# A change to a kernel

A Trainium2 kernel in raw Bass. Each change is traced through the code before it is run; then its result is given, and at the end why.

## The inputs

The reference program's inputs, by name, type and shape:

~~~text
L0_attn_x: float32 [2, 2048, 256]
L0_attn_means: float32 [8, 256]
L0_attn_prompt_weight: float32 [16, 256]
L0_attn_x_proj_weight: float32 [64, 256]
L0_attn_dt_projs_weight: float32 [256, 32]
L0_attn_dt_projs_bias: float32 [256]
L0_attn_A_logs: float32 [256, 16]
L0_attn_Ds: float32 [256]
L0_ffn_w_gate: float32 [256, 8]
L0_ffn_w1: float32 [8, 256, 512]
L0_ffn_w3: float32 [8, 256, 512]
L0_ffn_w2: float32 [8, 512, 256]
~~~

## The kernel

This version passes the check below. Parts that the changes do not touch are left out, as marked.

~~~python
from contextlib import ExitStack
import concourse.bass as bass
from concourse import mybir
F32 = mybir.dt.float32
U32 = mybir.dt.uint32
I32 = mybir.dt.int32
ALU = mybir.AluOpType
ACT = mybir.ActivationFunctionType
AX = mybir.AxisListType.X
P = 128
BATCH, LEN, D = 2, 2048, 256
TOK = BATCH * LEN
NT = TOK // P
KC = D // P
NB = 8
NS, DTR = 16, 32
NX = DTR + 2 * NS
E, H = 8, 512
HC = H // P
ROWW = D + 1
FT = (2 * TOK) // P + E - 1
FTP = FT + 1
CH = 512
NCH = TOK // CH
CPB = LEN // CH
TPC = CH // P
DG = 32
G = D // DG
NH = 4
RING = 4
SPI = G
SCAN_STEPS = (3, 4, 6, 7)
# ... lines 33 to 42 stand in the diff
    with ExitStack() as ctx:
        def sb(name, shape, dt=F32):
            return ctx.enter_context(nc.sbuf_tensor(name, shape, dt))
        def sem(name):
            return ctx.enter_context(nc.semaphore(name))
        def dram(name, shape):
            return nc.dram_tensor(name, shape, F32, kind="Internal").ap()
        xs_d = dram("xs_d", [TOK, D + 1])
# ... lines 51 to 68 stand in the diff
        whole = spare[:, 256:320].bitcast(I32)
        posf2 = spare[:, 320:384]
        prf = spare[:, 384:448].rearrange("p (a t) -> p a t", a=2)
        idp1 = spare[:, 448:480]
# ... lines 73 to 75 left out
        row = w2x[:, :].rearrange("p (t c) -> p t c", c=ROWW)
# ... lines 77 to 80 left out
        ids = sb("ids", [P, NT], U32)
        state = sb("state", [P, G * NH])
        keep = sb("keep", [P, NCH + 1])
# ... lines 84 to 95 stand in the diff
        ye = pool[:, 2560:3072].rearrange("p (s c) -> p s c", s=2)
        flat = ring[:, :, :, :].rearrange("p a b c -> p (a b c)")
# ... lines 98 to 105 left out
        ut = [v.rearrange("p (k c) -> p k c", k=KC) for v in (pool[:, 1032:2056], flat[:, 1032:2056], flat[:, 6144:7168])]
# ... lines 107 to 115 left out
        xin = ring[:, :, :, :].rearrange("p a b c -> p (a b c)").rearrange("p (t c) -> p t c", c=D)
        tmp = bc[:, :, :, :, :].rearrange("p a b c d -> p (a b c d)")
        room = [[tmp, 0, 2 * 2 * NH * CH], [late, 0, 4096]]
        def cut(n, parts=P):
            r = room[0] if room[0][1] + n <= room[0][2] else room[1]
            a = r[1]
            r[1] += n
            assert r[1] <= r[2]
            return r[0][0:parts, a:a + n]
# ... lines 125 to 131 stand in the diff
        lgT = cut(P)
        nat = cut(D * 3 + 64)
# ... lines 134 to 159 left out
        ct = cut(NB)
# ... lines 161 to 163 left out
        jt = cut(FTP, 1)
        ge = cut(FTP * NB, 1).rearrange("p (j k) -> p j k", k=NB)
        etf = cut(FTP, 1)
# ... lines 167 to 174 left out
        mrec = nat[0:NB, 3 * D + 1:3 * D + 2]
        pnat = cut(D, NS)
        xpnat = cut(D, NX)
# ... lines 178 to 184 stand in the diff
        fa = [ps("fa0", 512), ps("fa1", 512)]
        fb = [ps("fb0", 512), ps("fb1", 512)]
        pd = fb[1]
        pt = ps("pt", 512)
        py = ps("py", 512)
        pz = py
        rows_ps = [(fa[0][:, :], fb[0][:, :]), (pb[:, 0:512], pb[:, 512:1024])]
        x_ps = [fa[1][:, 0:CH // 2], fa[1][:, CH // 2:CH]]
# ... lines 193 to 209 stand in the diff
            eng.sem_inc(S["passed"], 1)
        def unit_index(chunk, g):
            return chunk * G + g
        def expert_turn(c, s):
            scans = len([m for m in SCAN_STEPS if m <= s])
            if isinstance(c, int) and c == 0:
                return s
            return c * (SPI + TPC) + (s + scans - TPC)
# ... lines 218 to 222 left out
        def landed(turn):
            return (turn + 2) * 16
        @block.sync
        def _(sp):
# ... lines 227 to 229 left out
            with sp.Fori(1, NCH // 2) as i:
                for h in range(2):
                    sp.wait_ge(x_sem[h], 16 * i)
                    apart(sp)
                    sp.dma_start(xin[:, bass.ds(8 * i + 4 * h, TPC), :],
                                 x_v[bass.ds(2 * i + h, 1), :, :, :].rearrange("o p j d -> (o p) j d")).then_inc(x_sem[h], 16)
# ... lines 236 to 242 stand in the diff
            xn_v = xn_d[0:TOK, :].rearrange("(q j p) d -> q p j d", p=P, j=TPC)
            for q in range(NCH):
                sp.wait_ge(S[f"ln_rows{q % 2}"], TPC * (q // 2 + 1))
                sp.dma_start(xn_v[q], row[:, TPC * q:TPC * q + TPC, 0:D]).then_inc(S["xn_put"], 16)
            xs_v = xs_d.rearrange("(q j p) c -> q p j c", p=P, j=TPC)
            def load_sorted(c):
                sp.wait_ge(S[f"xs_put{c // CPB}"], 16 * NT // BATCH)
                if c >= 2:
# ... lines 251 to 262 stand in the diff
                    sp.dma_start(dd_d[D * c + P * h:D * c + P * h + P, :],
                                 prep[c % 2]["dd"][h].rearrange("p k c -> p (k c)")).then_inc(S[f"dd_put{c % 2}{h}"], 16)
            def store_bc(c):
                sp.wait_ge(S["pr_xd"], c + 1)
# ... lines 267 to 272 stand in the diff
                    apart(sp)
                    sp.wait_ge(S["du_put"], unit_index(c, g) - 1)
                apart(sp)
# ... lines 276 to 278 left out
            def load_bc(c, parity, quarters=range(P // DG)):
                for q in quarters:
                    for r in range(2):
                        n = r * NS + NH * q
                        src = bc_d[bass.ds(c, 1), n:n + NH, :].rearrange("o n c -> o (n c)").to_broadcast([DG, NH * CH])
                        sp.dma_start(bc[DG * q:DG * q + DG, parity, r, :, :] if isinstance(parity, int) else
                                     bc[DG * q:DG * q + DG, bass.ds(parity, 1), r, :, :], src).then_inc(S["bc_in"], 16)
# ... lines 286 to 315 stand in the diff
                    load_bc(0, 0, [c - 2])
                if c == 3:
                    for h in range(KC):
# ... lines 319 to 335 stand in the diff
                        load_dd(c, s)
                    if s == 3:
                        if not isinstance(c, int):
                            sp.wait_ge(S["hc_done"], G * c)
                            apart(sp)
                        sp.wait_ge(S["bc_in"], 128 * (c + 1))
# ... lines 342 to 364 stand in the diff
            po.memset(ident[:, :], 0.0).then_inc(S["pool_step"], 1)
            po.memset(fold[:, :], 0.0).then_inc(S["pool_step"], 1)
            po.memset(tri, 1.0).then_inc(S["pool_step"], 1)
            po.wait_ge(S["pool_step"], 3)
# ... lines 369 to 392 left out
            po.wait_ge(S["ln_rows1"], NT // 2)
            po.wait_ge(S["pad_ready"], 1)
            po.dma_start(out[TOK:TOK + P, :], pad).then_inc(S["added"], 16)
            po.wait_ge(S["pos_ready"], 1)
            po.wait_ge(S["ln_rows0"], NT // 2)
# ... lines 398 to 430 stand in the diff
                    apart(po)
                po.wait_ge(S["added"], landed(turn - 1))
                apart(po)
                po.indirect_dma_start(out[:, :], bass.IndirectOffsetOnAxis(ap=meta.bitcast(U32)[:, slot, 0:1], axis=0),
                                      ye[:, parity, :], None, compute_op=ALU.add).then_inc(S["added"], 16)
            def add_scan(turn, c, n):
                po.wait_ge(S["yb_done"], c + 1)
                if not isinstance(c, int):
                    apart(po)
                po.wait_ge(S["added"], landed(turn - 1))
                apart(po)
                po.indirect_dma_start(out[:, :], bass.IndirectOffsetOnAxis(ap=idb[:, n:n + 1], axis=0), yb[:, n, :], None,
                                      compute_op=ALU.add).then_inc(S["added"], 16)
# ... lines 444 to 450 stand in the diff
                    for half in range(2):
                        states = slice(NH // 2 * half, NH // 2 * (half + 1))
                        c_rows = bc[:, 0, 1, states, :].rearrange("p n c -> p (n c)") if isinstance(c, int) else \
# ... lines 454 to 461 stand in the diff
            with po.Fori(1, NCH) as c:
# ... lines 463 to 470 stand in the diff
            po.wait_ge(S["added"], landed(REST_TURN + len(REST_ADDS) - 1))
        @block.scalar
        def _(ac):
            for group, name in ((((mnat, means_in), (pnat, prompt_in), (xpnat, xproj_in),
                                  (dtnat, dtw_in.rearrange("(k p) r -> p k r", p=P)),
# ... lines 476 to 482 stand in the diff
                for dst, src in group:
                    ac.dma_start(dst, src).then_inc(S[name], 16)
            ac.wait_ge(S["const_in"], 16 * CONST_LOADS)
            ac.wait_ge(S["norm_sq"], 1)
# ... lines 487 to 516 left out
            ac.wait_ge(S["const2_in"], 16 * CONST2_LOADS)
            ac.activation(aneg[:, :], aneg[:, :], ACT.Exp).then_inc(S["aneg_exp"], 1)
            def take_u(c):
                ac.wait_ge(S["pr_tr"], c + 1)
# ... lines 521 to 526 stand in the diff
                xd = prep[c % 2]["xd"]
                ac.wait_ge(S["pr_x"], c + 1)
                if c >= 2:
                    ac.wait_ge(S[f"bc_put{c % 2}"], 32 * (c // 2))
                    for h in range(KC):
                        ac.wait_ge(S[f"pr_dp{h}"], c - 1)
                ac.copy(xd, x_ps[c % 2]).then_inc(S["pr_xd"], 1)
# ... lines 534 to 549 left out
            def exps(c, g):
# ... lines 551 to 558 left out
                for n in range(NH):
                    ins = ac.activation(ring[:, g % RING, n, :], dd[:, g % 2, 0, :], ACT.Exp,
                                        scale=aneg[:, NH * g + n:NH * g + n + 1])
# ... lines 562 to 574 left out
            def hand_over(c):
# ... lines 576 to 579 left out
                ac.copy(yb[:, :, :].rearrange("p t c -> p (t c)"), ya[:, :, :].rearrange("p t c -> p (t c)")).then_inc(S["yb_done"], 1)
            def take_sum(c, g):
                u = unit_index(c, g)
                ac.wait_ge(S["sum_done"], u + 1)
# ... lines 584 to 602 stand in the diff
                ac.copy(xt[:, parity, :], bank[:, 0:D]).then_inc(S["xt_done"], 1)
            def tanh(j, parity):
                ac.wait_ge(S["a_done"], j + 1)
                ac.activation(sg[:, parity, :], fa[parity][:, :], ACT.Tanh, scale=0.5).then_inc(S["tanh_done"], 1)
# ... lines 607 to 665 left out
        def _(ve):
            chained = [0]
            def link(ins, base=0):
                chained[0] += 1
                ins.then_inc(S["chain"], 1)
# ... lines 671 to 677 stand in the diff
            link(ve.memset(keep[:, :], 1.0))
            ve.memset(keep[:, CPB:CPB + 1], 0.0).then_inc(S["dve_const"], 1)
            ve.wait_ge(S["const_in"], 16 * CONST_LOADS)
            ve.tensor_tensor_reduce(mjunk, mnat, mnat, 1.0, 0.0, ALU.mult, ALU.add, msum).then_inc(S["norm_sq"], 1)
# ... lines 682 to 687 left out
            with ve.Fori(0, NCH // 2) as i:
                base = i * LN_LINKS
                q8 = 2 * TPC * i
                for h in range(2):
                    ve.wait_ge(x_sem[h], 16 * (i + 1))
                    for t in range(TPC * h, TPC * h + TPC):
                        ins = ve.bn_stats(stats[:, t, :], xin[:, bass.ds(q8 + t, 1), :].rearrange("p o d -> p (o d)"))
                link(ins, base)
                apart(ve)
                for t in range(2 * TPC):
                    ins = ve.bn_aggr(mv[:, t, :], stats[:, t, :])
# ... lines 699 to 710 left out
                for t in range(TPC):
                    ve.tensor_scalar(row[:, bass.ds(q8 + t, 1), 0:D].rearrange("p o d -> p (o d)"),
                                     xin[:, bass.ds(q8 + t, 1), :].rearrange("p o d -> p (o d)"),
                                     mv[:, t, 0:1], rs[:, t:t + 1], ALU.subtract, ALU.mult).then_inc(S["ln_rows0"], 1)
            assert chained[0] - before_ln == LN_LINKS
# ... lines 716 to 734 stand in the diff
            def over_t(v):
                return v.rearrange("p (o k) -> p o k", o=1).to_broadcast([P, NT, NB])
# ... lines 737 to 754 left out
            half = NT * NB
# ... lines 756 to 795 left out
            for a, onehot in enumerate((o1, o2)):
                link(ve.tensor_tensor(eq, adr[:, 1, :, :], onehot, ALU.mult))
                link(ve.tensor_reduce(posf2[:, NT * a:NT * a + NT], eq, AX, ALU.add))
            link(ve.tensor_copy(whole, posf2))
            link(ve.tensor_scalar(whole, whole, P.bit_length() - 1, None, ALU.arith_shift_right))
# ... lines 801 to 811 stand in the diff
                link(ve.tensor_reduce(one, lo2, AX, ALU.add))
                link(ve.tensor_tensor(per_chunk[:, :].rearrange("p (b c) -> p b c", b=BATCH),
                                      one.rearrange("p (b o) -> p b o", o=1).to_broadcast([NB, BATCH, CPB]),
                                      c512.rearrange("p (b c) -> p b c", b=BATCH), ALU.subtract))
            def cluster_rows(c):
                if c >= 2:
                    ve.wait_ge(S["pr_x"], c - 1)
                if c:
                    ve.wait_ge(S["pr_os"], c)
# ... lines 821 to 842 stand in the diff
                ve.wait_ge(S["inv_step"], NGRP)
                link(ve.tensor_scalar(tab[:, :, 1], inv[:, 0, :], 0.0, padid, ALU.is_equal, ALU.mult))
                link(ve.scalar_tensor_tensor(tab.bitcast(U32)[:, :, 0], inv[:, 0, :], -1.0, tab[:, :, 1], ALU.add, ALU.add))
                ve.tensor_copy(tab[:, :, 1], inv[:, 1, :]).then_inc(S["tab_ready"], 1)
# ... lines 847 to 849 left out
            def prepare(c):
# ... lines 851 to 853 left out
                for h in range(KC):
                    ve.wait_ge(S["pr_ab"], KC * c + h + 1)
                    if c >= 2:
                        ve.wait_ge(S[f"dd_put{c % 2}{h}"], 16 * (c // 2))
                    ve.tensor_scalar(buf["dd"][h][:, 0, :], delta_ps[h][:, :], dtb[:, h:h + 1], 0.0, ALU.add,
# ... lines 859 to 867 stand in the diff
                    ve.wait_ge(S["pr_ln"], n + 1)
                    ve.wait_ge(S["pr_re"], n + 1)
                    ve.tensor_tensor(delta, delta, buf["el"][h], ALU.add).then_inc(S["pr_de"], 1)
# ... lines 871 to 873 left out
            def unit(c, g, parity):
                u = unit_index(c, g)
                ve.wait_ge(S["du_put"], u + 1)
                for half2 in range(2):
# ... lines 878 to 887 left out
                    for m in range(2):
                        n = 2 * half2 + m
                        r = ring[:, g % RING, n, :]
                        ve.tensor_tensor_scan(r, r, pb[:, CH * m:CH * m + CH], state[:, NH * g + n:NH * g + n + 1],
                                              ALU.mult, ALU.add).then_inc(S["scan_done"], 1)
                ve.wait_ge(S["scan_done"], 4 * u + 4)
                go_on = keep[:, c + 1:c + 2] if isinstance(c, int) else keep[:, bass.ds(c + 1, 1)]
# ... lines 895 to 907 stand in the diff
                s = sg[:, parity, :]
                ve.scalar_tensor_tensor(s, s, 1.0, fa[parity][:, :], ALU.add, ALU.mult).then_inc(S["s1_done"], 1)
                ve.wait_ge(S["s1_done"], j + 1)
                ve.wait_ge(S["b_done"], j + 1)
                ve.scalar_tensor_tensor(s, s, 0.5, fb[0][:, :], ALU.mult, ALU.mult).then_inc(S["silu_done"], 1)
# ... lines 913 to 924 left out
        def _(pe):
# ... lines 926 to 928 left out
            for k in range(KC):
# ... lines 930 to 934 left out
                for at in (0, NX):
                    ins = pe.matmul(pt[at:at + DTR, 192 + P * k:192 + P * k + P], dtnat[:, k, :], ident[:, :], start=True,
# ... lines 937 to 939 left out
            for k in range(KC):
                ins = pe.matmul(py[0:NB, 0:NS], mT[:, k, :], pT[:, k, :], start=(k == 0), stop=(k == KC - 1))
            ins.then_inc(S["ln_mm"], 2)
            pe.wait_ge(S["cp_ready"], 1)
            def turn_tokens(q):
# ... lines 945 to 947 left out
                for t in range(TPC):
                    pe.wait_ge(S[f"ln_rows{h}"], TPC * (q // 2) + t + 1)
                    for k, dst in enumerate((fa[h], fb[h])):
                        ins = pe.transpose(dst[:, P * t:P * t + P], row[:, TPC * q + t, P * k:P * k + P], ident[:, :])
# ... lines 952 to 975 left out
            def turn_rows(c):
                pe.wait_ge(S[f"xs_in{c % 2}"], 16 * (c // 2 + 1))
                if c == 0:
                    pe.wait_ge(S["ln_ev"], 2 * NCH)
                elif c == 1:
                    pe.wait_ge(S["ffn_pos_ready"], 1)
                else:
                    pe.wait_ge(S["pr_ut"], KC * (c - 1))
                for t in range(TPC):
                    for k in range(KC):
                        ins = pe.transpose(rows_ps[c % 2][k][:, P * t:P * t + P], prep[c % 2]["xsr"][:, t, P * k:P * k + P],
                                           ident[:, :])
                ins.then_inc(S["pr_tr"], 1)
            def project(c):
# ... lines 990 to 995 left out
                for k in range(KC + 1):
                    lhs, rhs = (xprojT[:, k, :], ut[c % 3][:, k, :]) if k < KC else (cpT[:, :], buf["osort"])
                    for to, tokens in halves:
                        ins = pe.matmul(x_ps[c % 2][to, :], lhs, rhs[:, tokens], start=(k == 0), stop=(k == KC),
                                        tile_position=(0, to.start))
                ins.then_inc(S["pr_x"], 1)
            def project_delta(c):
                pe.wait_ge(S["pr_xd"], c + 1)
                for turn, done in ((0, "pr_dh"), (1, "pr_dp")):
                    for h in range(KC):
                        n = (h + turn) % 2
                        at = NX * n
# ... lines 1008 to 1011 left out
                        pe.matmul(delta_ps[h][:, CH // 2 * n:CH // 2 * n + CH // 2], dtwT[at:at + DTR, P * h:P * h + P],
                                  prep[c % 2]["xd"][at:at + DTR, :], start=True, stop=True,
                                  tile_position=(at, 0)).then_inc(S[f"{done}{h}"], 1)
            def fold_states(c, g):
                u = unit_index(c, g)
# ... lines 1017 to 1026 stand in the diff
                pe.wait_ge(S["y1_done"], u + 1)
                if not (isinstance(c, int) and c == 0 and g == 0):
                    pe.wait_ge(S["ya_done"], u)
# ... lines 1030 to 1055 stand in the diff
                return pe.value_load(etab[0:1, bass.ds(j, 1)], min_val=0, max_val=E - 1)
            def up(j, parity, e):
                pe.wait_ge(S["xt_done"], j + 1)
                for w, dst, done in ((w1, fa[parity], S["a_done"]), (w3, fb[0], S["b_done"])):
                    if w is w3 and not (isinstance(j, int) and j == 0):
                        pe.wait_ge(S["silu_done"], j)
                    for k in range(KC):
                        ins = pe.matmul(dst[:, :], xt[:, parity, P * k:P * k + P],
                                        w[:, bass.ds(e * (KC * H) + H * k, H)], start=(k == 0), stop=(k == KC - 1))
                    ins.then_inc(done, 1)
            def turn_h(j, parity):
                pe.wait_ge(S["silu_done"], j + 1)
                for k in range(HC):
                    ins = pe.transpose(pt[:, P * k:P * k + P], sg[:, parity, P * k:P * k + P], ident[:, :])
                ins.then_inc(S["htr_done"], 1)
            def down(j, e):
                pe.wait_ge(S["ht_done"], j + 1)
                for k in range(HC):
                    ins = pe.matmul(py[:, 0:D], ht[:, P * k:P * k + P],
                                    w2[:, bass.ds(e * (HC * D) + D * k, D)], start=(k == 0), stop=(k == HC - 1))
                ins.then_inc(S["w2_done"], 1)
            pe.wait_ge(S["pr_de"], KC * NCH)
# ... lines 1078 to 1086 stand in the diff
                elif not (isinstance(c, int) and c == 0):
                    turn_y(c - 1, k + G - 3)
                if k >= 2:
# ... lines 1090 to 1093 left out
            def units_read(c, k):
                first = isinstance(c, int) and c == 0
# ... lines 1096 to 1099 left out
            def turn(c):
                e_down, e_up = expert_of(SPI * c), expert_of(SPI * c + 1)
                for s in range(SPI):
                    j = SPI * c + 1 + s
                    up(j, (s + 1) % 2, e_up)
                    e_next = expert_of(j + 1) if s + 1 < SPI else None
                    turn_h(j - 1, s % 2)
# ... lines 1107 to 1113 stand in the diff
                    down(j - 1, e_down)
                    e_down, e_up = e_up, e_next
# ... lines 1116 to 1119 left out
            for j in REST:
# ... lines 1121 to 1126 left out
                if j + 1 < FT:
                    after_scan = j - REST[0] >= 3
                    if after_scan:
# ... lines 1130 to 1136 stand in the diff
                e_down, e_up = e_up, e_next
            pe.wait_ge(S["ht_done"], FT - 1)
            turn_h(FT - 1, (FT - 1) % 2)
            pe.wait_ge(S["ye_done"], FT)
# ... lines 1141 to 1155 left out
    for i, (shape, dtype) in enumerate(_OUTS):
# ... lines 1157 to 1162 left out
~~~

## The check

Each version is built for the chip and then run in the instruction-level simulator with its race detector on. The run must end, and the outputs must be finite and agree with the reference within bounds. A version can fail by a data race, a semaphore race, a deadlock, NaN or inf, wrong values, a read of memory that it has not written, or a refusal by the build. The simulator fills memory that was never written with NaN and refuses most reads of bytes that still belong to an earlier tile.

## Change 1, to the kernel above

~~~diff
--- before.py
+++ after.py
@@ -33,10 +33,10 @@
 REST_SCAN_STEPS = (1, 2, 3, 4)
 assert len(SCAN_STEPS) == TPC and SCAN_STEPS[-1] == SPI - 1
 REST = range(SPI * NCH + 1, FT)
-CONST_LOADS, CONST2_LOADS = 5, 7
+CONST_LOADS, CONST2_LOADS = 5, 6 + G
 GRP = 8
 NGRP = 2 * NT // GRP
-HELD = E // 2
+HOT = 3
 EPS_LN, EPS_NORM = 1e-5, 1e-12
 BIG = 3.0e38
 def program(nc, x_in, means_in, prompt_in, xproj_in, dtw_in, dtb_in, alog_in, ds_in, gate_in, w1_in, w3_in, w2_in, out):
@@ -51,18 +51,17 @@
         xn_d = dram("xn_d", [TOK + P, D])
         bc_d = dram("bc_d", [NCH, 2 * NS, CH])
         dd_d = dram("dd_d", [NCH * D, 2 * CH])
+        u_d = dram("u_d", [NCH * D, CH])
         ring = sb("ring", [P, RING, NH, CH])
         bc = sb("bc", [P, 2, 2, NH, CH])
         late = sb("late", [P, 2 * 2 * CH + 2 * TPC * D])
         dd = late[:, 0:2048].rearrange("p (s r c) -> p s r c", s=2, r=2)
         w1 = sb("w1", [P, E * KC * H])
         w3 = sb("w3", [P, E * KC * H])
-        held = w1[:, HELD * KC * H:E * KC * H]
-        oh_b = [w3[:, g * GRP * 2 * FTP:(g + 1) * GRP * 2 * FTP].rearrange("p (t a j) -> p t a j", t=GRP, a=2)
-                for g in range(NGRP - 1)] + [held[:, 0:GRP * 2 * FTP].rearrange("p (t a j) -> p t a j", t=GRP, a=2)]
-        oh_a = [held[:, (h + 2) * GRP * P - P * GRP // 2:(h + 3) * GRP * P - P * GRP // 2].rearrange("p (t j) -> p t j", t=GRP)
-                for h in range(2)]
-        spare = held[:, 3584:4096]
+        oh_b = [w3[:, h * GRP * 2 * FTP:(h + 1) * GRP * 2 * FTP].rearrange("p (t a j) -> p t a j", t=GRP, a=2)
+                for h in range(HOT)]
+        oh_a = [w3[:, 3456 + h * GRP * P:3456 + (h + 1) * GRP * P].rearrange("p (t j) -> p t j", t=GRP) for h in range(HOT)]
+        spare = w3[:, 6528:7040]
         iota128 = spare[:, 0:P]
         low = spare[:, 128:192]
         high = spare[:, 192:256]
@@ -84,12 +83,14 @@
         aneg = sb("aneg", [P, G * NH])
         ident = sb("ident", [P, P])
         fold = sb("fold", [P, DG])
+        skip = sb("skip", [DG, D])
         y1 = sb("y1", [P, P])
         meta = sb("meta", [P, SPI, 2])
         tab = sb("tab", [P, FTP, 2])
         etab = sb("etab", [1, FTP], I32)
         pool = sb("pool", [P, 5128])
-        xr = pool[:, 0:512].rearrange("p (s c) -> p s c", s=2)
+        xr = [pool[:, at:at + D] for at in (0, 256, 3072, 3328)]
+        ug = pool[0:DG, 3584:4608].rearrange("p (s c) -> p s c", s=2)
         xt = pool[:, 512:1024].rearrange("p (s c) -> p s c", s=2)
         sg = pool[:, 1024:2048].rearrange("p (s c) -> p s c", s=2)
         ht = pool[:, 2048:2560]
@@ -125,7 +126,7 @@
         xnT = cut(2 * KC * CH).rearrange("p (s k c) -> p s k c", s=2, k=KC)
         lg = cut(NT * 16).rearrange("p (t c) -> p t c", c=16)
         pad = cut(D)
-        dsb = cut(D)
+        dcol = cut(G, DG)
         ones = cut(2 * NB * NT)
         tri = cut(P)
         wg = cut(KC * DG).rearrange("p (k c) -> p k c", k=KC)
@@ -178,7 +179,6 @@
         dtnat = cut(KC * DTR).rearrange("p (k r) -> p k r", k=KC)
         mT = cut(KC * NB).rearrange("p (k r) -> p k r", k=KC)
         pT = cut(KC * NS).rearrange("p (k r) -> p k r", k=KC)
-        skip = pool[:, 5128 - TPC * D:5128].rearrange("p (t c) -> p t c", c=D)
         def ps(name, cols):
             return ctx.enter_context(nc.psum_tensor(name, [P, cols], F32))
         pb = ps("pb", 1024)
@@ -193,17 +193,18 @@
         inv = py[:, 0:2 * FTP].rearrange("p (a j) -> p a j", a=2)
         delta_ps = [fb[1], pt]
         names = """passed x_in0 x_in1 const_in const2_in pad_ready xn_put w13_in w2_in ln_stats ln_var ln_sd ln_rows0 ln_rows1
-        ln_tr ln_ev ln_mm ln_lgt ln_back acc_ready acc_put pool_const dve_const small_tr small_cp cp_ready norm_sq
+        ln_tr ln_ev ln_mm ln_lgt ln_back skip_ready acc_put pool_const dve_const small_tr small_cp cp_ready norm_sq
         norm_sqrt norm_ready sqrt_v sqrt_done chain masks_ready ranks_ready gap_ready exp_gap probs_ready pos_ready
-        ffn_pos_ready pool_step xs_put0 xs_put1 oh_a_done oh_e_done oh_i_done oh_b_done inv_step tab_ready aneg_exp xs_in0 xs_in1 pr_tr pr_ut pr_os pr_x
+        ffn_pos_ready pool_step xs_put0 xs_put1 oh_a_done oh_e_done oh_b_done oh_p_done inv_step tab_ready aneg_exp xs_in0 xs_in1 pr_tr pr_ut pr_os pr_x
         pr_xd pr_dp0 pr_dp1 pr_dh0 pr_dh1 pr_ab pr_ex pr_ln pr_de pr_du bc_put0 bc_put1 dd_put00 dd_put01 dd_put10
-        dd_put11 pr_ids pr_re bc_in dd_in0 dd_in1 exp_done du_put dbu_done scan_done h_ready hc_done sum_done y1_done
-        ytr_done ya_done yb_done idb_done meta_in0 meta_in1 xr_in0 xr_in1 xtr_done xt_done a_done b_done tanh_done s1_done silu_done
+        dd_put11 u_put0 u_put1 u_put2 ug_in0 ug_in1 pr_ids pr_re bc_in dd_in0 dd_in1 exp_done du_put dbu_done scan_done h_ready hc_done sum_done y1_done
+        ytr_done ya_done yb_done idb_done meta_in0 meta_in1 xr_in0 xr_in1 xr_in2 xr_in3 xtr_done xt_done a_done b_done tanh_done s1_done silu_done
         htr_done ht_done w2_done ye_done added""".split()
         S = {n: sem(n) for n in names}
         x_sem = [S["x_in0"], S["x_in1"]]
         dd_in = [S["dd_in0"], S["dd_in1"]]
-        xr_in = [S["xr_in0"], S["xr_in1"]]
+        xr_in = [S[f"xr_in{k}"] for k in range(4)]
+        ug_in = [S["ug_in0"], S["ug_in1"]]
         meta_in = [S["meta_in0"], S["meta_in1"]]
         block = ctx.enter_context(nc.Block())
         def apart(eng):
@@ -236,7 +237,11 @@
             def load_up(e, w, src):
                 sp.dma_start(w[:, e * KC * H:(e + 1) * KC * H].rearrange("p (k h) -> p k h", k=KC),
                              src[e].rearrange("(k p) h -> p k h", p=P)).then_inc(S["w13_in"], 16)
-            for e in range(HELD):
+            acc_v = out[0:TOK, :].rearrange("(q j p) d -> q p j d", p=P, j=TPC)
+            for q in range(NCH):
+                sp.wait_ge(x_sem[q % 2], 16 * (q // 2 + 1))
+                sp.dma_start(acc_v[q], xin[:, TPC * q:TPC * q + TPC, :]).then_inc(S["acc_put"], 16)
+            for e in range(E):
                 load_up(e, w1, w1_in)
             sp.wait_ge(S["pad_ready"], 1)
             sp.dma_start(xn_d[TOK:TOK + P, :], pad).then_inc(S["xn_put"], 16)
@@ -251,12 +256,9 @@
                     sp.wait_ge(S["pr_tr"], c - 1)
                     sp.wait_ge(S["pr_ids"], c - 1)
                 sp.dma_start(prep[c % 2]["xsr"], xs_v[c]).then_inc(S[f"xs_in{c % 2}"], 16)
-            acc_v = out[0:TOK, :].rearrange("(q j p) d -> q p j d", p=P, j=TPC)
-            for q in range(NCH):
-                if q == NCH // 2:
-                    load_sorted(0)
-                sp.wait_ge(S["acc_ready"], q + 2)
-                sp.dma_start(acc_v[q], xin[:, TPC * q:TPC * q + TPC, :]).then_inc(S["acc_put"], 16)
+            def store_u(c):
+                sp.wait_ge(S["pr_ut"], KC * (c + 1))
+                sp.dma_start(u_d[D * c:D * c + D, :].rearrange("(k p) t -> p k t", p=P), ut[c % 3]).then_inc(S[f"u_put{c % 3}"], 16)
             def store_dd(c):
                 for h in range(KC):
                     sp.wait_ge(S["pr_du"], KC * c + h + 1)
@@ -267,6 +269,11 @@
                 for n in range(2):
                     sp.dma_start(bc_d[c][:, CH // 2 * n:CH // 2 * n + CH // 2],
                                  prep[c % 2]["xd"][NX * n + DTR:NX * n + NX, :]).then_inc(S[f"bc_put{c % 2}"], 16)
+            def load_u(c, g):
+                if not (isinstance(c, int) and c == 0 and g < 2):
+                    sp.wait_ge(S["sum_done"], unit_index(c, g) - 1)
+                    apart(sp)
+                sp.dma_start(ug[:, g % 2, :], u_d[bass.ds(unit_index(c, g) * DG, DG), :]).then_inc(ug_in[g % 2], 16)
             def load_dd(c, g):
                 if not (isinstance(c, int) and c == 0 and g < 2):
                     sp.wait_ge(S["exp_done"], unit_index(c, g) - 1)
@@ -286,30 +293,35 @@
             def load_down(e):
                 sp.dma_start(w2[:, e * HC * D:(e + 1) * HC * D].rearrange("p (k d) -> p k d", k=HC),
                              w2_in[e].rearrange("(k p) d -> p k d", p=P)).then_inc(S["w2_in"], 16)
+            load_sorted(0)
             sp.wait_ge(S["acc_put"], 16 * NCH)
+            sp.wait_ge(S["ln_rows0"], NT // 2)
+            sp.wait_ge(S["ln_rows1"], NT // 2)
             load_sorted(1)
             def load_meta(j, slot, parity):
                 sp.dma_start(meta[:, slot, :], tab[:, bass.ds(j, 1), :].rearrange("p o c -> p (o c)")).then_inc(meta_in[parity], 16)
             load_sorted(2)
+            store_u(0)
             store_bc(0)
             for c in range(NCH):
                 if c + 3 < NCH:
                     load_sorted(c + 3)
                 if c + 1 < NCH:
+                    store_u(c + 1)
                     store_bc(c + 1)
                 store_dd(c)
                 if c == 0:
                     for h in range(2):
                         sp.wait_ge(S[f"xs_put{h}"], 16 * NT // BATCH)
                     sp.wait_ge(S["xn_put"], 16 * (NCH + 1))
-                if c < NCH // 2:
-                    for e in (2 * c, 2 * c + 1):
-                        load_down(e)
-                else:
-                    if c == NCH // 2:
-                        sp.wait_ge(S["inv_step"], NGRP)
-                    for e in (2 * c - NCH, 2 * c - NCH + 1):
-                        load_up(e, w3, w3_in)
+                    sp.wait_ge(S["inv_step"], NGRP)
+                    sp.wait_ge(S["tab_ready"], 1)
+                    for j in range(4):
+                        if j >= 2:
+                            sp.wait_ge(meta_in[j % 2], 16)
+                        load_meta(j, j, j % 2)
+                load_down(c)
+                load_up(c, w3, w3_in)
                 if c == 2:
                     sp.wait_ge(S["bc_put0"], 32)
                 if 2 <= c < 2 + P // DG:
@@ -319,17 +331,14 @@
                         sp.wait_ge(S[f"dd_put0{h}"], 16)
                     load_dd(0, 0)
                     load_dd(0, 1)
-            sp.wait_ge(S["tab_ready"], 1)
-            for e in range(HELD, E):
-                load_up(e, w1, w1_in)
-            for j in range(4):
-                if j >= 2:
-                    sp.wait_ge(meta_in[j % 2], 16)
-                load_meta(j, j, j % 2)
             for n in range(KC * 2):
                 sp.wait_ge(S[f"dd_put{n // 2}{n % 2}"], 16 * NCH // 2)
             for n in range(2):
                 sp.wait_ge(S[f"bc_put{n}"], 32 * NCH // 2)
+            for n in range(3):
+                sp.wait_ge(S[f"u_put{n}"], 16 * ((NCH - 1 - n) // 3 + 1))
+            load_u(0, 0)
+            load_u(0, 1)
             def turn(c):
                 for s in range(SPI):
                     if not (isinstance(c, int) and s < 2):
@@ -342,23 +351,25 @@
                         if not isinstance(c, int):
                             apart(sp)
                     j = SPI * c + 1 + s
-                    sp.wait_ge(S["xtr_done"], j + 1)
+                    sp.wait_ge(S["xtr_done"], j + 2)
                     if not isinstance(c, int):
                         apart(sp)
-                    sp.wait_ge(meta_in[s % 2], 16 * (SPI // 2 * c + (s + 2) // 2 + 1))
+                    sp.wait_ge(meta_in[(s + 1) % 2], 16 * (SPI // 2 * c + (s + 3) // 2 + 1))
                     if not isinstance(c, int):
                         apart(sp)
-                    load_meta(j + 3, (s + 4) % SPI, s % 2)
+                    load_meta(j + 4, (s + 5) % SPI, (s + 1) % 2)
+                    if not (isinstance(c, int) and s < 2):
+                        load_u(c, s)
                     if 3 <= s < 3 + P // DG:
                         load_bc((c + 1) % NCH, (c + 1) % 2, [s - 3])
             turn(0)
             with sp.Fori(1, NCH) as c:
                 turn(c)
             for j in REST:
-                if j + 3 < FT:
-                    sp.wait_ge(S["xtr_done"], j + 1)
-                    sp.wait_ge(meta_in[(j + 3) % 2], 16 * ((j + 1) // 2 + 1))
-                    load_meta(j + 3, (j + 3) % SPI, (j + 3) % 2)
+                if j + 4 < FT:
+                    sp.wait_ge(S["xtr_done"], j + 2)
+                    sp.wait_ge(meta_in[j % 2], 16 * ((j + 2) // 2 + 1))
+                    load_meta(j + 4, (j + 4) % SPI, j % 2)
             sp.wait_ge(S["bc_in"], 128 * (NCH + 1))
         @block.gpsimd
         def _(po):
@@ -398,33 +409,26 @@
             po.wait_ge(S["pool_const"], 3)
             for t in range(NT):
                 scatter(xs_d, pos_a, t, S[f"xs_put{t // (NT // BATCH)}"])
-            po.wait_ge(S["ffn_pos_ready"], 1)
-            po.wait_ge(S["pool_const"], 10)
-            for g in range(NGRP):
-                shape, at = [P, GRP, FTP], GRP * g % NT
-                po.wait_ge(S["oh_e_done"], g + 1)
-                po.tensor_tensor(oh_b[g][:, :, 0, :], oh_b[g][:, :, 1, :],
-                                 idp1[:, at:at + GRP].rearrange("p (t o) -> p t o", o=1).to_broadcast(shape),
-                                 ALU.mult).then_inc(S["oh_i_done"], 1)
-                po.wait_ge(S["oh_i_done"], g + 1)
-                po.tensor_tensor(oh_b[g][:, :, 1, :], oh_b[g][:, :, 1, :],
-                                 prf[:, g * GRP // NT, at:at + GRP].rearrange("p (t o) -> p t o", o=1).to_broadcast(shape),
-                                 ALU.mult).then_inc(S["oh_b_done"], 1)
-            def gather(j, slot, parity):
-                po.wait_ge(meta_in[parity], 16 * (j // 2 + 1) if isinstance(j, int) else 8 * j + (16 if parity == 0 else 8))
-                if not isinstance(j, int):
+            def gather(j, slot):
+                fixed = isinstance(j, int)
+                po.wait_ge(meta_in[slot % 2], 16 * (j // 2 + 1) if fixed else 8 * j + (16 if slot % 2 == 0 else 8))
+                if not fixed:
                     apart(po)
-                if not isinstance(j, int) or j >= 2:
-                    po.wait_ge(S["xtr_done"], j - 1)
-                if not isinstance(j, int):
+                if not fixed or j >= 4:
+                    po.wait_ge(S["xtr_done"], j - 3)
+                if not fixed:
                     apart(po)
-                po.indirect_dma_start(xr[:, parity, :], None, xn_d[:, :],
-                                      bass.IndirectOffsetOnAxis(ap=meta.bitcast(U32)[:, slot, 0:1], axis=0)).then_inc(xr_in[parity], 16)
+                po.indirect_dma_start(xr[slot % 4], None, xn_d[:, :],
+                                      bass.IndirectOffsetOnAxis(ap=meta.bitcast(U32)[:, slot, 0:1], axis=0)).then_inc(xr_in[slot % 4], 16)
             po.wait_ge(S["xn_put"], 16 * (NCH + 1))
             po.wait_ge(S["pr_tr"], NCH - 1)
             po.wait_ge(S["pr_ids"], NCH - 1)
-            for j in range(3):
-                gather(j, j, j % 2)
+            gather(0, 0)
+            gather(1, 1)
+            for h in range(KC):
+                po.wait_ge(S[f"dd_put0{h}"], 16 * NCH // 2)
+            gather(2, 2)
+            gather(3, 3)
             def add_expert(turn, j, slot, parity):
                 po.wait_ge(S["ye_done"], j + 2)
                 if not isinstance(j, int):
@@ -444,7 +448,9 @@
             po.wait_ge(S["acc_put"], 16 * NCH)
             def turn(c):
                 for s in range(SPI):
-                    gather(SPI * c + 3 + s, (s + 3) % SPI, (s + 1) % 2)
+                    gather(SPI * c + 4 + s, (s + 4) % SPI)
+                    if s in SCAN_STEPS and not isinstance(c, int):
+                        add_scan(expert_turn(c, s) - 1, c - 1, SCAN_STEPS.index(s))
                     po.wait_ge(S["h_ready"], unit_index(c, s) + 1)
                     if not isinstance(c, int):
                         apart(po)
@@ -454,8 +460,6 @@
                             bc[:, bass.ds(c % 2, 1), 1, states, :].rearrange("p o n c -> p (o n c)")
                         r = ring[:, s % RING, states, :].rearrange("p n c -> p (n c)")
                         ins = po.tensor_tensor(r, r, c_rows, ALU.mult)
-                        if half == 0 and s in SCAN_STEPS and not isinstance(c, int):
-                            add_scan(expert_turn(c, s) - 1, c - 1, SCAN_STEPS.index(s))
                     ins.then_inc(S["hc_done"], 1)
                     add_expert(expert_turn(c, s), SPI * c + s, s, s % 2)
             turn(0)
@@ -463,8 +467,8 @@
                 turn(c)
             for i, (kind, n) in enumerate(REST_ADDS):
                 if kind == "expert":
-                    if n + 3 < FT:
-                        gather(n + 3, (n + 3) % SPI, (n + 3) % 2)
+                    if n + 4 < FT:
+                        gather(n + 4, (n + 4) % SPI)
                     add_expert(REST_TURN + i, n, n % SPI, n % 2)
                 else:
                     add_scan(REST_TURN + i, NCH - 1, n)
@@ -476,7 +480,7 @@
                                   (wg[:, :, NB:2 * NB], gate_in.rearrange("(k p) e -> p k e", p=P))), "const_in"),
                                 ((*((dtb[:, k:k + 1], dtb_in[P * k:P * k + P].rearrange("(p o) -> p o", o=1))
                                     for k in range(KC)),
-                                  (dsb, ds_in.rearrange("(o d) -> o d", o=1).to_broadcast([P, D])),
+                                  *((dcol[:, g:g + 1], ds_in[DG * g:DG * g + DG].rearrange("(p o) -> p o", o=1)) for g in range(G)),
                                   *((aneg[DG * q:DG * q + DG, :].rearrange("p (g n) -> p g n", g=G),
                                      alog_in.rearrange("(g d) (q n) -> q d g n", d=DG, n=NH)[q])
                                     for q in range(P // DG))), "const2_in")):
@@ -521,6 +525,7 @@
                 if c >= 3:
                     ac.wait_ge(S["pr_x"], c - 2)
                     ac.wait_ge(S["pr_du"], KC * (c - 2))
+                    ac.wait_ge(S[f"u_put{c % 3}"], 16 * (c // 3))
                 for k in range(KC):
                     ac.copy(ut[c % 3][:, k, :], rows_ps[c % 2][k]).then_inc(S["pr_ut"], 1)
             def take_x(c):
@@ -584,19 +589,27 @@
                 if not (isinstance(c, int) and c == 0 and g == 0):
                     ac.wait_ge(S["ytr_done"], u)
                 ac.copy(y1[:, :], pz[:, 256:384]).then_inc(S["y1_done"], 1)
+            def weigh(g):
+                ac.wait_ge(S["oh_b_done"], g + 1)
+                for t in range(GRP):
+                    at = GRP * g + t
+                    ins = ac.activation(oh_b[g % HOT][:, t, 1, :], oh_b[g % HOT][:, t, 1, :], ACT.Copy,
+                                        scale=prf[:, at // NT, at % NT:at % NT + 1])
+                ins.then_inc(S["oh_p_done"], 1)
+            for g in range(NGRP - 2):
+                weigh(g)
             take_u(0)
+            weigh(NGRP - 2)
             take_x(0)
+            weigh(NGRP - 1)
             for c in range(NCH):
-                if 0 < c and c + 1 < NCH:
+                if c + 1 < NCH:
                     take_u(c + 1)
                 softplus_abs(c)
                 softplus_exp(c)
-                if 0 < c and c + 1 < NCH:
+                if c + 1 < NCH:
                     take_x(c + 1)
                 softplus_ln(c)
-                if c == 0:
-                    take_u(1)
-                    take_x(1)
             ac.wait_ge(S["aneg_exp"], 2)
             def evac_xt(j, parity, bank=pt):
                 ac.wait_ge(S["xtr_done"], j + 1)
@@ -671,7 +684,6 @@
                 ve.wait_ge(S["chain"], base + chained[0])
             ve.memset(wg[:, :, 2 * NB:DG], 0.0)
             ve.memset(pad, 0.0).then_inc(S["pad_ready"], 1)
-            ve.sem_inc(S["acc_ready"], 1)
             ve.memset(ones, 1.0)
             ve.memset(state[:, :], 0.0)
             ve.memset(cpT[:, :], 0.0)
@@ -716,19 +728,9 @@
             chained[0] = before_ln + LN_LINKS * (NCH // 2)
             ve.wait_ge(S["ln_rows0"], NT // 2)
             ve.engine_nop().then_inc(S["sqrt_v"], 1)
-            def start_sums(first, end):
-                before = chained[0]
-                with ve.Fori(first, end) as q:
-                    x_q = xin[:, bass.ds(TPC * q, TPC), :]
-                    ve.wait_ge(S["acc_ready"], q + 1)
-                    link(ve.tensor_tensor(skip, row[:, bass.ds(TPC * q, TPC), 0:D],
-                                          dsb.rearrange("p (o d) -> p o d", o=1).to_broadcast([P, TPC, D]), ALU.mult),
-                         q - first if first else q)
-                    ve.tensor_tensor(x_q, x_q, skip, ALU.add).then_inc(S["acc_ready"], 1)
-                chained[0] = before + end - first
-            ve.wait_ge(S["const2_in"], 16 * CONST2_LOADS)
-            ve.wait_ge(S["ln_rows1"], NT // 4)
-            start_sums(0, NCH // 2)
+            ve.tensor_tensor(skip[:, :].rearrange("p (g d) -> p g d", g=G),
+                             ident[0:DG, 0:DG].rearrange("p (o d) -> p o d", o=1).to_broadcast([DG, G, DG]),
+                             dcol.rearrange("p (g o) -> p g o", o=1).to_broadcast([DG, G, DG]), ALU.mult).then_inc(S["skip_ready"], 1)
             ve.wait_ge(S["ln_rows1"], NT // 2)
             def over_k(v):
                 return v.rearrange("p (t o) -> p t o", o=1).to_broadcast([P, NT, NB])
@@ -801,11 +803,6 @@
             link(ve.tensor_copy(high, whole))
             link(ve.scalar_tensor_tensor(low, high, -float(P), posf2, ALU.mult, ALU.add))
             ve.engine_nop().then_inc(S["ffn_pos_ready"], 1)
-            last = NB - 1
-            link(ve.tensor_tensor(ge[:, :, 0:last], jt.rearrange("p (j o) -> p j o", o=1).to_broadcast([1, FTP, last]),
-                                  ct[0:1, 0:last].rearrange("p (o k) -> p o k", o=1).to_broadcast([1, FTP, last]), ALU.is_ge))
-            link(ve.tensor_reduce(etf, ge[:, :, 0:last], AX, ALU.add))
-            link(ve.tensor_copy(etab[:, :], etf))
             diag = ident[0:NB, 0:NB].rearrange("p (o k) -> p o k", o=1).to_broadcast([NB, BATCH, NB])
             for src, at, one, per_chunk in ((ex, 0, lo1, lo_c), (cs, NT // BATCH - 1, hi1, hi_c)):
                 link(ve.tensor_tensor(lo2, src[0:NB, 0:half].rearrange("p (b k i) -> p b k i", **by_i)[:, :, :, at], diag, ALU.mult))
@@ -821,22 +818,22 @@
                 osort = prep[c % 2]["osort"]
                 link(ve.tensor_scalar(over, iota512[:, :], hi_c[:, c:c + 1], None, ALU.is_ge))
                 ve.scalar_tensor_tensor(osort, iota512[:, :], lo_c[:, c:c + 1], over, ALU.is_ge, ALU.subtract).then_inc(S["pr_os"], 1)
-            cluster_rows(0)
-            cluster_rows(1)
-            start_sums(NCH // 2, NCH)
-            ve.wait_ge(S["acc_ready"], NCH + 1)
             ve.wait_ge(S["aneg_exp"], 1)
             ve.tensor_scalar(aneg[:, :], aneg[:, :], -1.0, None, ALU.mult).then_inc(S["aneg_exp"], 1)
-            def tile_hot(g):
+            def one_hots(g):
+                at = GRP * g % NT
                 shape = [P, GRP, FTP]
-                ve.tensor_tensor(oh_b[g][:, :, 1, :], iota128[:, 0:FTP].rearrange("p (o j) -> p o j", o=1).to_broadcast(shape),
+                if g >= HOT:
+                    ve.wait_ge(S["inv_step"], g - HOT + 1)
+                ve.tensor_tensor(oh_b[g % HOT][:, :, 1, :], iota128[:, 0:FTP].rearrange("p (o j) -> p o j", o=1).to_broadcast(shape),
                                  high[:, GRP * g:GRP * g + GRP].rearrange("p (t o) -> p t o", o=1).to_broadcast(shape),
                                  ALU.is_equal).then_inc(S["oh_e_done"], 1)
-            def row_hot(g):
+                ve.wait_ge(S["oh_e_done"], g + 1)
+                ve.tensor_tensor(oh_b[g % HOT][:, :, 0, :], oh_b[g % HOT][:, :, 1, :],
+                                 idp1[:, at:at + GRP].rearrange("p (t o) -> p t o", o=1).to_broadcast(shape),
+                                 ALU.mult).then_inc(S["oh_b_done"], 1)
                 shape = [P, GRP, P]
-                if g >= 2:
-                    ve.wait_ge(S["inv_step"], g - 1)
-                ve.tensor_tensor(oh_a[g % 2], iota128.rearrange("p (o j) -> p o j", o=1).to_broadcast(shape),
+                ve.tensor_tensor(oh_a[g % HOT], iota128.rearrange("p (o j) -> p o j", o=1).to_broadcast(shape),
                                  low[:, GRP * g:GRP * g + GRP].rearrange("p (t o) -> p t o", o=1).to_broadcast(shape),
                                  ALU.is_equal).then_inc(S["oh_a_done"], 1)
             def slot_table():
@@ -859,9 +856,6 @@
                                      ALU.max).then_inc(S["pr_re"], 1)
                 if c + 2 < NCH:
                     cluster_rows(c + 2)
-                if 2 <= c <= NGRP // 2:
-                    row_hot(2 * c - 2)
-                    row_hot(2 * c - 1)
                 for h in range(KC):
                     n = KC * c + h
                     delta, du = buf["dd"][h][:, 0, :], buf["dd"][h][:, 1, :]
@@ -895,13 +889,18 @@
                 ve.tensor_scalar(state[:, NH * g:NH * g + NH], ring[:, g % RING, :, CH - 1], go_on, None,
                                  ALU.mult).then_inc(S["h_ready"], 1)
             for g in range(NGRP):
-                tile_hot(g)
-            for g in range(2):
-                row_hot(g)
+                one_hots(g)
+                if g in (4, 6):
+                    cluster_rows(g // 2 - 2)
+            last = NB - 1
+            link(ve.tensor_tensor(ge[:, :, 0:last], jt.rearrange("p (j o) -> p j o", o=1).to_broadcast([1, FTP, last]),
+                                  ct[0:1, 0:last].rearrange("p (o k) -> p o k", o=1).to_broadcast([1, FTP, last]), ALU.is_ge))
+            link(ve.tensor_reduce(etf, ge[:, :, 0:last], AX, ALU.add))
+            link(ve.tensor_copy(etab[:, :], etf))
             take_ids(0)
             for c in range(NCH):
                 prepare(c)
-                if c == NCH - 3:
+                if c == 0:
                     slot_table()
             def silu(j, parity):
                 ve.wait_ge(S["tanh_done"], j + 1)
@@ -1017,10 +1016,14 @@
                 pe.wait_ge(S["hc_done"], u + 1)
                 if not (isinstance(c, int) and c == 0 and g == 0):
                     pe.wait_ge(S["y1_done"], u)
+                pe.wait_ge(ug_in[g % 2], 16 * (c * (G // 2) + g // 2 + 1))
+                for q in range(TPC):
+                    pe.matmul(pz[DG * q:DG * q + DG, 256:384], skip[:, DG * g:DG * g + DG], ug[:, g % 2, P * q:P * q + P],
+                              start=True, stop=False, tile_position=(0, DG * q))
                 for n in range(NH):
                     for q in range(TPC):
                         ins = pe.matmul(pz[DG * q:DG * q + DG, 256:384], fold[:, :], ring[:, g % RING, n, P * q:P * q + P],
-                                        start=(n == 0), stop=(n == NH - 1), tile_position=(0, DG * q))
+                                        start=False, stop=(n == NH - 1), tile_position=(0, DG * q))
                 ins.then_inc(S["sum_done"], 1)
             def turn_y(c, g):
                 u = unit_index(c, g)
@@ -1030,26 +1033,26 @@
                 pe.transpose(pz[:, 384:512], y1[:, :], ident[:, :]).then_inc(S["ytr_done"], 1)
             def invert(g):
                 pe.wait_ge(S["oh_a_done"], g + 1)
-                pe.wait_ge(S["oh_b_done"], g + 1)
+                pe.wait_ge(S["oh_p_done"], g + 1)
                 for t in range(GRP):
-                    ins = pe.matmul(py[:, 0:2 * FTP], oh_a[g % 2][:, t, :], oh_b[g][:, t, :, :].rearrange("p a j -> p (a j)"),
+                    ins = pe.matmul(py[:, 0:2 * FTP], oh_a[g % HOT][:, t, :], oh_b[g % HOT][:, t, :, :].rearrange("p a j -> p (a j)"),
                                     start=(g == 0 and t == 0), stop=(g == NGRP - 1 and t == GRP - 1))
                 ins.then_inc(S["inv_step"], 1)
+            for g in range(NGRP - 2):
+                invert(g)
             turn_rows(0)
+            invert(NGRP - 2)
             for c in range(NCH):
                 project(c)
-                if 0 < c < NCH - 1:
+                if c == 0:
+                    invert(NGRP - 1)
+                if c < NCH - 1:
                     turn_rows(c + 1)
                 project_delta(c)
-                if c == 0:
-                    turn_rows(1)
-                if 0 < c <= NGRP // 2:
-                    invert(2 * c - 2)
-                    invert(2 * c - 1)
-            def turn_x(j, parity, landed, bank=pt):
-                pe.wait_ge(xr_in[parity], landed)
+            def turn_x(slot, landed, bank=pt):
+                pe.wait_ge(xr_in[slot], landed)
                 for k in range(KC):
-                    ins = pe.transpose(bank[:, P * k:P * k + P], xr[:, parity, P * k:P * k + P], ident[:, :])
+                    ins = pe.transpose(bank[:, P * k:P * k + P], xr[slot][:, P * k:P * k + P], ident[:, :])
                 ins.then_inc(S["xtr_done"], 1)
             def expert_of(j):
                 apart(pe)
@@ -1078,9 +1081,10 @@
             pe.wait_ge(S["pr_xd"], NCH)
             pe.wait_ge(S["w13_in"], 16 * 2 * E)
             pe.wait_ge(S["tab_ready"], 1)
-            turn_x(0, 0, 16)
+            pe.wait_ge(S["skip_ready"], 1)
+            turn_x(0, 16)
             up(0, 0, expert_of(0))
-            turn_x(1, 1, 16)
+            turn_x(1, 16)
             def fold_units(c, k):
                 if k >= 3:
                     turn_y(c, k - 3)
@@ -1107,7 +1111,7 @@
                     pe.wait_ge(S["ye_done"], j)
                     fold_units(c, s)
                     pe.wait_ge(S["ht_done"], j)
-                    turn_x(j + 1, s % 2, 16 * (SPI // 2 * c + (s + 2) // 2 + 1))
+                    turn_x((s + 2) % 4, 16 * (SPI // 4 * c + (s + 2) // 4 + 1))
                     units_read(c, s)
                     if isinstance(c, int) and s == 0:
                         pe.wait_ge(S["w2_in"], 16 * E)
@@ -1130,7 +1134,7 @@
                         pe.wait_ge(S["ya_done"], G * NCH)
                     else:
                         pe.wait_ge(S["ht_done"], j)
-                    turn_x(j + 1, (j + 1) % 2, 16 * ((j + 1) // 2 + 1), pd if after_scan else pt)
+                    turn_x((j + 1) % 4, 16 * ((j + 1) // 4 + 1), pd if after_scan else pt)
                 if j - REST[0] < 3:
                     units_read(NCH, j - REST[0])
                 down(j - 1, e_down)
~~~

### Trace

1. The diff, in order.
- Constants: CONST2_LOADS becomes 6 + G; HOT = 3.
- DRAM `u_d` is added. `oh_b`, `oh_a` and `spare` now lie in `w3`, `oh_b` and `oh_a` with three slots each.
- SBUF `skip` [32,256] is added. `xr` gets four slots in `pool`; `ug` takes `pool[0:32, 3584:4608]`. `dsb` becomes `dcol` = `cut(G, DG)`.
- Semaphores: `acc_ready` and `oh_i_done` go; `skip_ready`, `oh_p_done`, `u_put*`, `ug_in*`, `xr_in2/3` come.
- sync: the copy of `xin` to `out` moves early, all of w1 loads early, `store_u`/`load_u` are new, `load_meta` leads by four.
- gpsimd: one-hot products go; `gather` leads by four; `add_scan` moves up.
- scalar: `dcol` loads, `weigh`, a new `take_u`/`take_x` order.
- vector: `start_sums` goes, `skip` is built, `one_hots` replaces two helpers.
- tensor: skip matmuls open the fold group; `invert` moves early; `turn_x` uses slots.

2. w3 layout. `oh_b` slots are 8·144 = 1152 wide, three ending at 3456. `oh_a` slots are 1024 wide, ending at 6528. `spare` ends at 7040, below 8·2·512 = 8192. Does a w3 load overwrite them too soon? `load_up(c, w3, w3_in)` follows `sp.wait_ge(S["inv_step"], NGRP)` and `tab_ready` at c = 0. All eight inverts have then read the slots, so this closes.

3. One-hot ring. Trip g = 0: vector writes slot 0, raises `oh_e_done`, waits for it, writes half 0, raises `oh_b_done`; `weigh(0)` scales half 1 and raises `oh_p_done`; `invert(0)` waits for `oh_p_done` 1 and `oh_a_done` 1. Trip g = 3 reuses slot 0 behind `inv_step` 1; g = 7 uses slot 1 behind `inv_step` 5. The rewrite is held by the reader's count.

4. Can the early inverts deadlock? tensor: inverts 0–5, `turn_rows(0)`, invert 6, `project(0)`, invert 7. scalar: weigh 0–5, `take_u(0)`, weigh 6, `take_x(0)`, weigh 7. vector emits `cluster_rows(0)` after g = 4, so `osort` is available for `project(0)`; one-hots 5–7 need `inv_step` 3–5, all before `turn_rows(0)`. Then `slot_table` runs at c = 0. No cycle shows.

5. Early copy of `xin`. The DMA waits for `x_sem[q % 2]` at 16·(q//2+1), so q = 7 needs 64 on x_in1. `xin` is the ring, which chunk-1 rows later overwrite; `load_sorted(1)` waits for `acc_put` 128 and both `ln_rows`. The writers of `ut[1]` follow from `xs_in1`, so they are behind it.

6. Gather slots. Tile j goes to j % 4. `turn_x` in turn c, step s treats tile 8c+s+2 and waits for 16·(2c+(s+2)//4+1): c = 0, s = 0 gives 16, s = 2 gives 32, c = 7, s = 7 gives 16·17 = 272. Tile 65 is the 17th on slot 1, so it agrees. Reuse waits for `xtr_done` j−3, meaning tile j−4 was transposed. For `meta`, even j waits for 8j+16, odd for 8j+8; j = 5 gives 48, the third load on that parity. These agree.

7. `ug` and `u_d`. `load_u(0,0)` follows all `u_put` counts: n = 0 and 1 have three chunks, 48; n = 2 has two, 32; 3+3+2 = 8 chunks. Reuse for unit u waits for `sum_done` u−1, so unit u−2 was folded. `fold_states` waits for `ug_in` at 16·(4c + g//2 + 1). The SP step s loads unit s after `xtr_done` s+3, raised in tensor step s; unit s is folded later. What `pool` columns 3584:4608 held before stands in left-out lines; the load follows every printed `dd_put` and `bc_put`.

8. Skip matmuls in PSUM. Each q writes `pz[32q:32q+32, 256:384]` with `start=True`, then the folds use `start=False`. The Trainium skill's "PSUM — Partial Sum Buffer" page says the first flag clears bits over the bank and the written quadrants only; four q are four quadrants, so each quadrant is cleared once and folds add afterwards. `skip` is guarded by `pe.wait_ge(S["skip_ready"], 1)`. The operands are SBUF, legal here.

9. Who writes what `skip` is built from? The scalar queue loads `dcol[:, g:g+1]` with `.then_inc(S[name], 16)`, name `const2_in`. Two dtb, eight dcol and four aneg loads make 14 = 6 + 8, so the count agrees. The reader is vector's `ve.tensor_tensor(skip..., dcol..., ALU.mult)`. Which wait covers it?

10. The removed block carried `ve.wait_ge(S["const2_in"], 16 * CONST2_LOADS)` ahead of `start_sums`, which read `dsb`. In the new code the lines in front of the read are `ve.wait_ge(S["ln_rows0"], NT // 2)`, raised by vector's own instructions, and an `engine_nop`. Earlier printed waits are `const_in`, `x_sem` and the `chain` waits of `link`, raised by vector's own instructions. `const_in` counts the five loads of the other group. x_in0 and x_in1 count input DMAs.

11. Could scalar supply the order? Its own `ac.wait_ge(S["const2_in"], ...)` stands directly before the aneg Exp, and vector sees it through `ve.wait_ge(S["aneg_exp"], 1)`, which comes after the ranking work, well after the `skip` build. So `dtb` and `aneg` remain covered, but `dcol` does not.

12. Could queue order supply it? The const2 DMAs follow the const ones on one queue. The Trainium skill's "DMA: Bandwidth & Descriptors" page says completion is not in issue order per engine and the full semaphore count is what shows that data landed. Thus the 8 `dcol` writes and the vector read have no edge in the printed lines. Lines 682–687 and 699–710 are left out; that the passing version placed the wait at `start_sums` argues against an earlier one there.

13. Ranking. Layout, slots and counts close in steps 2–8. The unordered `dcol` read remains, present on every schedule even if the small loads land early: timing may leave the values right, but nothing orders the accesses. The forecast is that the race detector reports the load of `dcol` against vector's read, before any output is compared.

Verdict before the run: it fails with a data race (chance of passing: 14 in 100).

### Result

The version failed with a data race.

~~~text
RaceCondition: Single-core race (core 0)
READ(bc) without proper synchronization with prior op WRITE(bc) that updates const2_in to 48, but this READ only waited on const2_in >= 0. The prior op is SDMA packets on HWDGE queue of Activation (qActDynamicHW) engines 0,1,2,3,4,5,6,7,8,9,10,11,12,13,14,15 (#7 on engine 0).
Prior Instruction I-1500 : ACT DMACopy out=[dt.float32@bc_set+2816:[[8192, 32], [1, 1]]] in=[dt.float32@in_L0_attn_Ds_dram_set:[[1, 32], [1, 1]]] queue=qActDynamicHW mode=Copy oob_is_err=True cce_op=AluOpType.bypass single_packet=False ant_dge_precooked=True  update:S[const2_in]+=16
Current Instruction I-2615 : DVE TensorTensor out=[dt.float32@skip_set:[[256, 32], [1, 256]]] in=[dt.float32@ident_set:[[128, 32], [0, 8], [1, 32]], dt.float32@bc_set+2816:[[8192, 32], [1, 8], [0, 32]]] op=AluOpType.mult  update:S[skip_ready]++1
~~~

## Trying a fix

Steps 9 to 12 found it. `in_L0_attn_Ds_dram_set` at `bc_set+2816`, 32 partitions and one column, is a `dcol` load; the 48 belongs to that write, while `>= 0` is what I-2615, the `skip` build, waited for. The repair must supply the full count, 16·14 = 224. Beside the aneg negation, the later `diag` read of `ident` also lies behind the build.

~~~diff
--- before.py
+++ after.py
@@ -729,7 +729,4 @@
             ve.wait_ge(S["ln_rows0"], NT // 2)
             ve.engine_nop().then_inc(S["sqrt_v"], 1)
-            ve.tensor_tensor(skip[:, :].rearrange("p (g d) -> p g d", g=G),
-                             ident[0:DG, 0:DG].rearrange("p (o d) -> p o d", o=1).to_broadcast([DG, G, DG]),
-                             dcol.rearrange("p (g o) -> p g o", o=1).to_broadcast([DG, G, DG]), ALU.mult).then_inc(S["skip_ready"], 1)
             ve.wait_ge(S["ln_rows1"], NT // 2)
             def over_k(v):
@@ -819,4 +816,8 @@
                 link(ve.tensor_scalar(over, iota512[:, :], hi_c[:, c:c + 1], None, ALU.is_ge))
                 ve.scalar_tensor_tensor(osort, iota512[:, :], lo_c[:, c:c + 1], over, ALU.is_ge, ALU.subtract).then_inc(S["pr_os"], 1)
+            ve.wait_ge(S["const2_in"], 16 * CONST2_LOADS)
+            ve.tensor_tensor(skip[:, :].rearrange("p (g d) -> p g d", g=G),
+                             ident[0:DG, 0:DG].rearrange("p (o d) -> p o d", o=1).to_broadcast([DG, G, DG]),
+                             dcol.rearrange("p (g o) -> p g o", o=1).to_broadcast([DG, G, DG]), ALU.mult).then_inc(S["skip_ready"], 1)
             ve.wait_ge(S["aneg_exp"], 1)
             ve.tensor_scalar(aneg[:, :], aneg[:, :], -1.0, None, ALU.mult).then_inc(S["aneg_exp"], 1)
~~~

The full count orders all eight `dcol` loads before the read. Scalar starts those loads without needing `skip`, and the tensor engine asks for `skip_ready` only after preparation, so no cycle arises. `dcol` must stay intact longer, but `dsb` was read even later in the passing version. The main risk is a second fault that the first race hid, in the `pool` columns of `ug` or in the moved one-hots. Chance of passing: 72 in 100.

The patched version deadlocked.

~~~text
DeadlockException: Deadlock detected!
simulate(): machine quiescent with 15 timeline(s) still parked — deadlock:
  Core 0: SP waits for an instruction of its own.
  The program has branches, so an instruction said to be still to come may never run.
  Core 0: SP is stuck at I-306 (DMACopy, kernel.py:302): meta_in0 (Sem193) is 32 and must be >= 48. SP I-306 (DMACopy
~~~

### A second try, on top of the first

The first fault is gone and another one that it hid now shows. The message, which is cut, has SP at I-306 with `meta_in0` at 32, needing 48. Startup loads tiles 0 to 3, two per parity, so `meta_in0` reaches 32. Change 1 moved `load_meta` in `turn` from `j + 3` to `j + 4`, with j = 1 + s: turn 0 begins with tile 5, and tile 4 is never loaded. At s = 1 the wait is 16·((1 + 3)//2 + 1) = 48, the count after tiles 0, 2 and 4. Pool's `gather(4, 4)` needs the same 48. The repair must load tile 4 before the turns, behind a wait for tile 2 at 32. Lowering the waits would leave `meta` slot 4 unwritten; the main and REST counts are consistent.

~~~diff
--- before.py
+++ after.py
@@ -317,7 +317,7 @@
                     sp.wait_ge(S["inv_step"], NGRP)
                     sp.wait_ge(S["tab_ready"], 1)
-                    for j in range(4):
+                    for j in range(5):
                         if j >= 2:
-                            sp.wait_ge(meta_in[j % 2], 16)
+                            sp.wait_ge(meta_in[j % 2], 16 * (j // 2))
                         load_meta(j, j, j % 2)
                 load_down(c)
~~~

Startup then gives 48 on `meta_in0` and 32 on `meta_in1`. Turn 0 waits for 32 at s = 0 and 48 at s = 1, and tiles 5 to 68 follow, then 69 and 70 in REST. Slot 4 is unused at startup. The new risk is in the loop, never yet run: a `meta` slot is rewritten eight tiles on, and the add that reads it must have landed. That order likely comes through `ye_done`, whose producer is left out. The `ug` columns are a further risk. Chance of passing: 73 in 100.

The patched version passed the check.

The run confirms both repairs together, though not on a chip. The `const2_in` wait cures the `dcol` race and the fifth `load_meta` cures the hang. Moving the `skip` build behind the ranking work gives up its early place. That move was not tested alone, and nothing printed shows that it was needed. That `ye_done` orders the reuse of a `meta` slot remains a guess at left-out lines.

## Why change 1 failed

The rule that decides the race is on the Trainium skill's page "DMA: Bandwidth & Descriptors": only the full semaphore count shows that the data has landed. In the passing kernel, `ve.wait_ge(S["const2_in"], 16 * CONST2_LOADS)` gave Vector that count before `start_sums` read `dsb`. A chip could read stale `dcol` bytes and build a wrong `skip`, so this is not only the checker's objection (not run).

The hang has its own rule: the preload has to cover every tile before the first one that the loop loads. A lead of three with four preloaded tiles fitted, since turn 0 began at tile 4; a lead of four needs five.

The trace in hindsight. The forecast was right. Step 10 decided it by listing the wait that left with the removed block; steps 9, 11 and 12 support it. Step 10 leans on left-out lines, which step 12 admits; the message's "only waited on const2_in >= 0" settles that doubt.

Step 6 is false in "These agree": it checks the waits of `gather` against the tile number but not whether each tile is loaded. The first patch let the run reach that hang, and `range(5)` in the patched version removes it. Step 13's "slots and counts close" falls with it.

To carry over. When a removed block held a semaphore wait, check every reader that relied on that wait, and every new reader of the data it covered: each still needs that order before it, which for DMA-loaded data means the full count. When a prefetch distance changes, check that the preload still covers every tile before the first one that the loop loads.
